# A change to a kernel

A Trainium2 kernel in raw Bass. Each change is traced through the code before it is run; then its result is given, and at the end why.

## The inputs

From the reference program:

~~~python
kernel_name = 'mk_perceiver_d2_seqx_r4_be23e5'
~~~

The reference program's inputs, by name, type and shape:

~~~text
x: float32 [32, 32, 256]
ctx_1024: float32 [32, 257, 256]
L0_xattn_w_q: float32 [256, 256]
L0_xattn_w_k: float32 [256, 256]
L0_xattn_w_v: float32 [256, 256]
L0_xattn_w_o: float32 [256, 256]
L0_xattn_b_o: float32 [256]
L0_attn_norm_w: float32 [256]
L0_attn_W_in: float32 [1024, 256]
L0_attn_conv_w: float32 [512, 1, 4]
L0_attn_conv_b: float32 [512]
L0_attn_W_x: float32 [192, 512]
L0_attn_W_dt: float32 [512, 64]
L0_attn_b_dt: float32 [512]
L0_attn_A_log: float32 [512, 64]
L0_attn_Dp: float32 [512]
L0_attn_W_out: float32 [256, 512]
L0_ffn_g1: float32 [256]
L0_ffn_g2: float32 [256]
L0_ffn_Wq: float32 [256, 256]
L0_ffn_Wkc: float32 [64, 256]
L0_ffn_Wvc: float32 [64, 256]
L0_ffn_Wo: float32 [256, 256]
L0_ffn_Wr: float32 [8, 256]
L0_ffn_expert_bias: float32 [8]
L0_ffn_sW1: float32 [256, 256]
L0_ffn_sW2: float32 [256, 256]
L0_ffn_sW3: float32 [256, 256]
L0_ffn_eW1: float32 [8, 256, 256]
L0_ffn_eW2: float32 [8, 256, 256]
L0_ffn_eW3: float32 [8, 256, 256]
L1_attn_Wq: float32 [256, 256]
L1_attn_Wk: float32 [256, 256]
L1_attn_Wv: float32 [256, 256]
L1_attn_conv_q: float32 [256, 4]
L1_attn_conv_k: float32 [256, 4]
L1_attn_conv_v: float32 [256, 4]
L1_attn_W_init: float32 [1, 16, 16, 16]
L1_attn_ln_gamma: float32 [16]
L1_attn_ln_beta: float32 [16]
L1_attn_Wg: float32 [256, 256]
L1_attn_Wo: float32 [256, 256]
L1_ffn_gate_w: float32 [256, 8]
L1_ffn_gate_b: float32 [8]
L1_ffn_w1: float32 [8, 256, 512]
L1_ffn_b1: float32 [8, 512]
L1_ffn_w2: float32 [8, 512, 256]
L1_ffn_b2: float32 [8, 256]
~~~

## The kernel

This version passes the check below. Parts that the changes do not touch are left out, as marked.

~~~python
from contextlib import ExitStack
import concourse.bass as bass
import numpy as np
from concourse import mybir
ALU = mybir.AluOpType
ACT = mybir.ActivationFunctionType
AX = mybir.AxisListType
F32 = mybir.dt.float32
BF16 = mybir.dt.bfloat16
U32 = mybir.dt.uint32
P = 128
B = 32
L = 32
T = B * L
D = 256
DC = D // P
HALF = 512
NH = T // HALF
TT = T // P
SK = 257
XH = 16
DK = D // XH
HPC = P // DK
DI = 512
IC = DI // P
NS = 64
KW = 4
E = 8
FH = 512
BIG = 1e30
NORMS = [(0, "xn", 2), (1, "mn", 2), (1, "mr", 0), (2, "fn", 2), (2, "fr", 0), (2, "f2", 0), (3, "dn", 2),
         (4, "tn", 2), (5, "gn", 2)]
DENSE = [(0, "xq", 4, 0, 4), (0, "xw", 4, 0, 0), (1, "mi", 8, 0, 8), (1, "mc", 8, 8, 0),
         (1, "mx", 6, 6, 0), (1, "md", 8, 8, 0), (1, "mz", 8, 8, 0),
         (1, "mo", 4, 0, 0), (2, "fq", 6, 0, 6), (2, "fw", 4, 0, 0), (4, "tp", 16, 16, 0), (4, "to", 4, 0, 0)]
SHARED = ([(0, f"slot_ctx{j}", f"x_ctx{j}", 16 * (B // 2)) for j in range(2)]
         + [(0, f"slot_row{j}", f"x_v2{j}", 16 * (B // 2)) for j in range(2)]
         + [(0, "tile_qblk", "x_qblk", DC * B), (0, "tile_norm", "x_norm", B), (0, "tile_rec", "x_rec", B)]
         + [(2, f"slot_wt{j}", f"fe_wt{j}", 32 * (E // 2 + j)) for j in range(2)]
         + [(3, f"slot_ctx{j}", f"d_ctx{j}", 16 * (TT // 2)) for j in range(2)]
         + [(3, f"slot_row{j}", f"d_out{j}", 16 * (TT // 2)) for j in range(2)]
         + [(3, "tile_qblk", "d_ms", TT), (3, "tile_norm", "d_tm", TT), (3, "tile_rec", "d_add", TT)]
         + [(5, f"slot_wt{j}", f"ge_wt{j}", 48 * (E // 2)) for j in range(2)])
class Sems:
    def __init__(self, nc, ctx, first):
        self.nc, self.ctx, self.made, self.base = nc, ctx, {}, {}
        self.count = {}
        for stage, n, means in NORMS:
            if stage >= first:
                for kind, events in (("in", 1), ("mean", means), ("xc", means), ("sq", NH), ("var", NH), ("sd", NH), ("rec", NH), ("bc", NH),
                                     ("out", NH if means else NH * DC)):
                    self.add(f"{n}_{kind}", f"norm_{kind}", events)
        for stage, n, groups, a, d in DENSE:
# ... lines 54 to 68 left out
    def at(self, name, n):
        return self[name], self.base.get(name, (name, 0))[1] + n
class Chain:
    def __init__(self, eng, sem):
        self.eng, self.sem, self.n = eng, sem, 0
    def link(self, ins):
        self.n += 1
        ins.then_inc(self.sem, 1)
        self.eng.wait_ge(self.sem, self.n)
    def step(self, ins):
        self.n += 1
        ins.then_inc(self.sem, 1)
    def sync(self):
        self.eng.wait_ge(self.sem, self.n)
def build(nc, A, out, first=0, last=5):
    ctx = ExitStack()
    with ctx:
        S = Sems(nc, ctx, first)
        ar = ctx.enter_context(nc.sbuf_tensor("arena", [P, 51 * 1024], F32))
        ps = ctx.enter_context(nc.psum_tensor("ps", [P, 8, HALF], F32))
# ... lines 89 to 107 left out
        EXTRA = 46 * K + 64
# ... lines 109 to 115 left out
        U = [view(2 * K * n, DC, T) for n in range(23)]
# ... lines 117 to 119 left out
        def load(sp, name, *pairs, shared=None):
            if shared:
                S.add(name, shared, 16 * len(pairs))
            for dst, src in pairs:
                sp.dma_start(dst, src).then_inc(S[name], 16)
            dma_n[name] = 16 * len(pairs)
        def half(v, c, h):
            return v[:, c, h * HALF:(h + 1) * HALF]
        def dense_pe(pe, name, groups, owners, banks):
            nb = len(banks)
            for g, (rows, pairs) in enumerate(groups):
                if g >= nb:
                    o = owners[g - nb]
                    pe.wait_ge(*S.at(f"{name}_ev_{o}", owners[:g - nb + 1].count(o)))
                for k, (lhsT, rhs) in enumerate(pairs):
                    dst = ps[0:rows, banks[g % nb], 0:rhs.shape[-1]]
                    last_mm = nc.tensor.matmul(dst, lhsT, rhs, start=(k == 0), stop=(k == len(pairs) - 1))
                last_mm.then_inc(S[f"{name}_mm"], 1)
        n_sd = view(CONST + 2040, TT)
        n_r = view(CONST + 2032, TT)
        def norm_pe(pe, name, src, sq, rms=False):
            if not rms:
# ... lines 142 to 146 left out
                pe.wait_ge(*S.at(f"{name}_xc", NH))
# ... lines 148 to 160 left out
        def norm_act(act, name, src, sq, eps_n, rms=False):
# ... lines 162 to 168 left out
            for h in range(NH):
                act.wait_ge(*S.at(f"{name}_var", h + 1))
                nc.scalar.activation(n_sd[:, 4 * h:4 * h + 4], ps[:, h, 4 * h:4 * h + 4], ACT.Sqrt,
                                     bias=eps[:, eps_n:eps_n + 1]).then_inc(S[f"{name}_sd"], 1)
        def norm_dve(ch, name, src, xc, dst, rms=False, gain=None):
            dve = ch.eng
            if not rms:
                for h in range(NH):
                    dve.wait_ge(*S.at(f"{name}_mean", h + 1))
                    sl = slice(h * HALF, (h + 1) * HALF)
                    nc.vector.tensor_tensor(xc[:, :, sl], src[:, :, sl],
                                            ps[:, h:h + 1, :].broadcast_to([P, DC, HALF]),
                                            ALU.subtract).then_inc(S[f"{name}_xc"], 1)
                dve.wait_ge(*S.at(f"{name}_xc", NH))
# ... lines 183 to 185 left out
            for h in range(NH):
                dve.wait_ge(*S.at(f"{name}_bc", h + 1))
                sl = slice(h * HALF, (h + 1) * HALF)
# ... lines 189 to 197 left out
            dve.wait_ge(*S.at(f"{name}_out", NH if gain is None else NH * DC))
# ... lines 199 to 220 left out
        def x_loads(sp):
# ... lines 222 to 230 left out
            sp.wait_ge(S["x_vlast"], 1)
# ... lines 232 to 241 left out
        def x_pe(pe):
# ... lines 243 to 251 left out
            mm.then_inc(S["x_vl"], 1)
# ... lines 253 to 279 left out
            def tail(b, j, i, vev):
                pe.wait_ge(S["x_norm"], b + 1)
                pe.wait_ge(S["x_vev"], vev)
                for t in range(3):
                    rows = min(P, SK - t * P)
# ... lines 285 to 290 left out
                for t in range(3):
                    pe.wait_ge(S[f"x_pt{t}ev"], b + 1)
                    for c in range(DC):
                        sl = slice(c * 256, (c + 1) * 256)
# ... lines 295 to 298 left out
                        mm = nc.tensor.matmul(ps[:, 7, sl], lhsT, rhs, start=(t == 0 and c == 0), stop=(t == 2),
                                              skip_group_check=True)
# ... lines 301 to 319 left out
        def x_act(act):
            act.wait_ge(S["ld_const"], dma_n["ld_const"])
            norm_act(act, "xn", Xn, Xo, 0)
            def keys(b, j):
                act.wait_ge(S["x_k"], b + 1)
                nc.scalar.copy(x0["kT"][j], ps[:, 4:6, 0:SK]).then_inc(S["x_kev"], 1)
            def exps(b, j):
                act.wait_ge(S["x_max"], b + 1)
                for g in range(4):
                    nc.scalar.activation(x0["p"][j][:, g, :], ps[:, g, 0:SK], ACT.Exp,
                                         bias=x0["st"][j][:, 0, g:g + 1],
                                         accum_out=x0["st"][j][:, 1, g:g + 1]).then_inc(S["x_exp"], 1)
            def turned(b):
                act.wait_ge(S["x_pt"], 3 * b + 1)
                act.wait_ge(S["x_or"], b + 1)
                nc.scalar.copy(x0["pT"][:, 0, :], ps[:, 4, :]).then_inc(S["x_pt0ev"], 1)
                act.wait_ge(S["x_pt"], 3 * b + 3)
                nc.scalar.copy(x0["pT2"][0:1, :], ps[0:1, 6, :]).then_inc(S["x_pt2ev"], 1)
# ... lines 338 to 351 left out
        def x_dve(ch):
# ... lines 353 to 361 left out
            dve.wait_ge(S["x_vl"], 1)
            nc.vector.tensor_copy(x0["vl"][0:B], ps[0:B, 0, 0:D]).then_inc(S["x_vlast"], 1)
# ... lines 364 to 436 left out
        m_xm = view(6 * K, IC, T)
        m_z = view(10 * K, IC, T)
        m_u = view(14 * K, IC, T)
        m_bb, m_cc, m_dt = view(18 * K, T), view(19 * K, T), view(40 * K + 512, T)
        m_part = bview(20 * K, 3, T)
        m_pick = bview(CONST + 1856, NS)
        m_delta = view(22 * K, IC, T)
        m_du = view(26 * K, IC, T)
# ... lines 445 to 447 left out
        m_cb = view(EXTRA + 2048, 2, HALF)
        m_win = view(42 * K, DC, 2 * DI)
        m_wx = view(38 * K, IC, 5 * 64)
        m_wdt = view(40 * K, DI)
        m_s = view(34 * K, IC, T)
        m_p = view(26 * K, IC, T)
        SM = CONST + 512
        m_wout = view(SM, IC, D)
        m_a = view(SM + 1024, IC, NS)
        m_cw = view(SM + 1280, IC, KW)
        m_cb1, m_dp, m_bdt, m_nw = (view(SM + 1296 + 4 * n, IC) for n in range(4))
        def m_load(sp):
            sp.wait_ge(*S.at("mn_in", 1))
            load(sp, "ld_m1", (m_nw[:, 0:DC], A["L0_attn_norm_w"]), (m_win, A["L0_attn_W_in"]))
            load(sp, "ld_m0", (m_cw, A["L0_attn_conv_w"]))
            load(sp, "ld_m", (m_cb1, A["L0_attn_conv_b"]), (m_dp, A["L0_attn_Dp"]), (m_bdt, A["L0_attn_b_dt"]),
                 (m_a, A["L0_attn_A_log"]), (m_wx, A["L0_attn_W_x"]),
                 (m_wdt[0:64], A["L0_attn_W_dt"]), (m_wout, A["L0_attn_W_out"]))
        MU = 2 * NS
        m_diag = view(EXTRA, IC, KW, P)
        def pair(v, cp, h):
# ... lines 469 to 506 stand in the diff
                    if not isinstance(nn, int) or nn >= 2:
                        pe.wait_ge(S[used], per * nn - per)
                    for part, lhsT in ((k, m_pick[:, bass.ds(n, 1)]), (2, identb[:, bass.ds(n + NS * k, 1)])):
                        mm = nc.tensor.matmul(ps[:, bank + par, :], lhsT.broadcast_to([P, P]),
                                              m_part[:, part, h * HALF:(h + 1) * HALF], start=(part == k), stop=(part == 2))
                    mm.then_inc(S[done], 1)
            def gather(w, n0, first_n, last_n):
                for cp in range(2):
                    pe.wait_ge(S["m_hc"], w + cp + 1)
                    for cc in range(2):
                        mm = nc.tensor.matmul(ps[:, 2 * cp + cc, :], ident,
                                              m_hc[:, 2 * n0 + cp, cc * HALF:(cc + 1) * HALF],
                                              start=first_n, stop=last_n, skip_group_check=True)
                    mm.then_inc(S["m_acc"], 1)
            for h in range(NH):
                o = NS * h
                if h:
                    pe.wait_ge(S["my_ev"], IC)
# ... lines 525 to 528 left out
                with pe.Fori(1, NS // 2 - 1) as i:
# ... lines 530 to 533 left out
                spread(o + NS - 1, NS - 1, 1, h)
                for n in range(NS - 3, NS):
                    gather(2 * (o + n), n % 2, False, n == NS - 1)
            pe.wait_ge(S["m_gate"], 4)
            pe.wait_ge(S["my_ev"], 2 * IC)
            dense_pe(pe, "mo", [(P, [(m_wout[:, k, m * P:(m + 1) * P], half(m_xm, k, h)) for k in range(IC)])
                                for m in range(DC) for h in range(NH)], "dddd", [4, 5, 6, 7])
        def m_act(act):
            act.wait_ge(S["ld_m0"], dma_n["ld_m0"])
            for c in range(IC):
                for j in range(KW):
                    nc.scalar.activation(m_diag[:, c, j, :], ident, ACT.Copy,
                                         scale=m_cw[:, c, j:j + 1]).then_inc(S["m_taps"], 1)
            norm_act(act, "mn", U[1], U[2], 0)
# ... lines 548 to 581 stand in the diff
                if not isinstance(nn, int) or nn >= 2:
                    act.wait_ge(S["m_hc"], 2 * nn - 2)
                nc.scalar.copy(m_cb[:, par, :], ps[:, 6 + par, :]).then_inc(S["m_cc"], 1)
            def decay(w, slot, cp, n, h):
                if not isinstance(w, int) or w >= 4:
                    act.wait_ge(S["m_hs"], w - 3)
                for cc in range(2):
                    c = 2 * cp + cc
                    nc.scalar.activation(
                        m_da[:, slot, cc * HALF:(cc + 1) * HALF].rearrange("p (b t) -> p b t", t=L)[:, :, 1:L],
                        half(m_delta, c, h).rearrange("p (b t) -> p b t", t=L)[:, :, 1:L], ACT.Exp,
# ... lines 593 to 601 stand in the diff
                    c_copy(o + n0, n0)
                with act.Fori(1, NS // 2) as i:
                    for n0 in range(2):
                        for cp in range(2):
                            decay(4 * i + (2 * o + 2 * n0 + cp), 2 * n0 + cp, cp, 2 * i + n0, h)
# ... lines 607 to 609 left out
        def m_dve(ch):
            dve = ch.eng
            norm_dve(ch, "mn", xT, U[1], U[1])
            signal("mr_in")
            dve.wait_ge(S["ld_m1"], dma_n["ld_m1"])
# ... lines 615 to 632 stand in the diff
                ch.link(nc.vector.tensor_scalar(p, e, LOG1P[-1], None, ALU.mult))
                for k in range(len(LOG1P) - 2, 0, -1):
                    ch.link(nc.vector.scalar_tensor_tensor(out=p, in0=p, scalar=LOG1P[k], in1=e,
# ... lines 636 to 641 stand in the diff
                dve.wait_ge(S["m_b"], nn + 1)
                for cp in range(2):
                    if not isinstance(w, int) or w >= 4:
                        dve.wait_ge(S["m_hc"], w + cp - 3)
                    nc.vector.tensor_tensor(two(m_h[:, 2 * n0 + cp, :]), pair(m_du, cp, h),
                                            ps[:, 4 + n0:5 + n0, :].broadcast_to([P, 2, HALF]),
                                            ALU.mult).then_inc(S["m_dbu"], 1)
            def scans(w, n0):
                for cp in range(2):
                    sl = 2 * n0 + cp
                    dve.wait_ge(S["m_dec"], 2 * w + 2 * cp + 2)
                    dve.wait_ge(S["m_dbu"], w + cp + 1)
                    nc.vector.tensor_tensor_scan(m_h[:, sl, :], m_da[:, sl, :], m_h[:, sl, :], 0.0,
                                                 ALU.mult, ALU.add).then_inc(S["m_hs"], 1)
            for h in range(NH):
                o = NS * h
# ... lines 658 to 661 left out
                with dve.Fori(1, NS // 2) as i:
# ... lines 663 to 666 left out
                for c in range(IC):
                    nc.vector.scalar_tensor_tensor(out=half(m_xm, c, h), in0=half(m_u, c, h),
# ... lines 669 to 671 left out
            for g in range(4):
                m, h = g // 2, g % 2
                dve.wait_ge(*S.at("mo_mm", g + 1))
                ch.link(nc.vector.tensor_tensor(half(xT, m, h), half(xT, m, h), ps[:, 4 + g, :], ALU.add))
        def m_pool(pool):
            pool.wait_ge(*S.at("mn_out", 2))
            nc.gpsimd.tensor_tensor(xT, xT, U[1], ALU.add).then_inc(S["m_res"], 1)
            nc.gpsimd.memset(m_da.rearrange("p a t -> p (a t)"), 0.0).then_inc(S["m_ready"], 1)
# ... lines 680 to 687 stand in the diff
                nc.gpsimd.tensor_tensor(m_du[:, :, sl], m_delta[:, :, sl], m_u[:, :, sl],
                                        ALU.mult).then_inc(S["m_dudone"], 1)
            def used(nn, w, n0):
                pool.wait_ge(S["m_cc"], nn + 1)
                for cp in range(2):
# ... lines 693 to 695 left out
                    nc.gpsimd.tensor_tensor(two(m_hc[:, 2 * n0 + cp, :]), two(m_h[:, 2 * n0 + cp, :]),
                                            m_cb[:, n0, :].unsqueeze(1).broadcast_to([P, 2, HALF]),
                                            ALU.mult).then_inc(S["m_hc"], 1)
            for h in range(NH):
                o = NS * h
                for n0 in range(2):
                    used(o + n0, 2 * (o + n0), n0)
                with pool.Fori(1, NS // 2) as i:
                    for n0 in range(2):
                        used(2 * i + (o + n0), 4 * i + 2 * (o + n0), n0)
                pool.wait_ge(S["my_ev"], IC * (h + 1))
                for cp in range(2):
                    nc.gpsimd.tensor_tensor(pair(m_xm, cp, h), pair(m_xm, cp, h), pair(m_z, cp, h),
# ... lines 709 to 724 left out
        def route_act(act, n, R, renorm):
            act.wait_ge(S[n + "_sub"], 1)
            nc.scalar.activation(R["pr"], R["lg"], ACT.Exp).then_inc(S[n + "_exp"], 1)
            if renorm:
                act.wait_ge(S[n + "_d"], 1)
                nc.scalar.activation(R["s"][:, 2, :], R["s"][:, 1, :], ACT.Exp).then_inc(S[n + "_e2"], 1)
        def route_dve(ch, n, R, renorm):
# ... lines 732 to 739 left out
            v.tensor_tensor(R["lg"], R["lg"], over_e(R["s"][:, 0, :]), ALU.subtract).then_inc(S[n + "_sub"], 1)
# ... lines 741 to 752 left out
            if renorm:
                v.tensor_tensor(R["s"][:, 1, :], w2, w1, ALU.subtract).then_inc(S[n + "_d"], 1)
# ... lines 755 to 766 left out
        def route_parts(ch, n, R):
            rest, part = R["cT"], R["part"]
            ch.eng.wait_ge(S[n + "_zero"], 1)
            for k in range(3):
                ins = nc.vector.tensor_copy(part[0:E, k, :], rest[0:E, :])
                if k == 2:
                    ins.then_inc(S[n + "_part"], 1)
# ... lines 774 to 907 left out
        def f_act(act):
# ... lines 909 to 915 left out
            for t in range(TT + 1):
                if t < TT:
                    act.wait_ge(S["f_max"], t + 1)
                    for hd in range(4):
                        nc.scalar.activation(f_S[t % 2][:, hd, :], f_S[t % 2][:, hd, :], ACT.Exp,
                                             bias=f_st[t % 2][:, 0, hd:hd + 1],
                                             accum_out=f_st[t % 2][:, 1, hd:hd + 1]).then_inc(S["f_exp"], 1)
                if t >= 1:
# ... lines 924 to 926 left out
                    nc.scalar.copy(f_pT[(t - 1) % 2], ps[:, 4 + (t - 1) % 2, :]).then_inc(S["f_ptev"], 1)
# ... lines 928 to 930 left out
            def gate(r, f):
# ... lines 932 to 934 left out
                nc.scalar.activation(f_sa[:, f, :], ps[:, 4, :], ACT.Silu).then_inc(S["fe_sa"], 1)
# ... lines 936 to 940 left out
        def f_dve(ch):
# ... lines 942 to 946 left out
            for g in range(6):
                dve.wait_ge(*S.at("fq_mm", g + 1))
                dst = half(f_q, g // 2, g % 2) if g < 4 else f_k[:, (g - 4) * HALF:(g - 3) * HALF]
# ... lines 950 to 980 left out
            def product(v, r, h, f, e):
                dve.wait_ge(S["fe_sa"], r + 1)
                dve.wait_ge(S["fe_ab"], 2 * r + 2)
                nc.vector.tensor_tensor(f_sb, f_sa[:, f, :], ps[:, 5, :], ALU.mult).then_inc(S["fe_sb"], 1)
                dve.wait_ge(S["fe_sb"], r + 1)
                if not isinstance(v, int) or v >= 2:
                    dve.wait_ge(S["fe_w2"], v - 1)
                if e:
                    dve.wait_ge(S["fe_c"], v - 1)
                    ins = nc.vector.tensor_tensor(f_h[h][:, f, :], f_sb, ps[:, 6 + h, :], ALU.mult)
                else:
                    ins = nc.vector.tensor_copy(f_h[h][:, f, :], f_sb)
                ins.then_inc(S["fe_h"], 1)
                dve.wait_ge(S["fe_h"], r + 1)
# ... lines 995 to 1023 left out
        d_m2 = U[3]
# ... lines 1025 to 1030 left out
        d_bb = view(40 * K, TT)
# ... lines 1032 to 1044 left out
        def d_load(sp):
# ... lines 1046 to 1064 left out
            def rows(g, j):
                sp.dma_start(d_ct[j][0:RT], A["ctx_rows"][:, bass.ds(g * SL, SL)]).then_inc(S[f"d_rows{j}"], 16)
            sp.wait_ge(S["d_choice"], 2 * L)
            rows(0, 0)
            rows(1, 1)
            with sp.Fori(1, TT // 2) as i:
                for j in range(2):
                    sp.wait_ge(S["d_exp"], 2 * i + j - 1)
                    rows(2 * i + j, j)
        def d_pe(pe):
            norm_pe(pe, "dn", xT, U[2])
            pe.wait_ge(S["d_tsq"], 1)
            for g in range(TT):
                for k in range(DC):
                    mm = nc.tensor.matmul(ps[:, 4, g:g + 1], U[2][:, k, g * P:(g + 1) * P], ones[:, 0:1],
                                          start=(k == 0), stop=(k == 1))
            mm.then_inc(S["d_bb"], 1)
            def tile(g, j, i):
                pe.wait_ge(S["d_xs"], g + 1)
# ... lines 1084 to 1086 left out
                for bi in range(SL):
                    own = slice(bi * SK, (bi + 1) * SK)
                    dst = ps[32 * bi:32 * bi + 32, j, 0:SK]
                    for k in range(DC):
                        nc.tensor.matmul(dst, d_xs[j][:, k, 32 * bi:32 * bi + 32], d_ctx[j][:, k, own],
# ... lines 1092 to 1094 left out
                    mm = nc.tensor.matmul(dst, ones, d_ss[j][:, own], start=False, stop=True)
# ... lines 1096 to 1101 left out
            for n in range(L):
                pe.wait_ge(S["d_v"], n + 1)
                j = L - 1 - n
                for t, rows in enumerate(ROWS):
                    mm = nc.tensor.transpose(
                        ps[0:rows, t, :].bitcast(BF16)[:, j * B:(j + 1) * B],
                        d_V[0:B, j, t * RT:t * RT + rows],
# ... lines 1109 to 1136 left out
        def d_act(act):
            norm_act(act, "dn", U[1], U[2], 0)
            act.wait_ge(*S.at("dn_out", 2))
            nc.scalar.activation(U[2], U[1], ACT.Square).then_inc(S["d_tsq"], 1)
# ... lines 1141 to 1157 left out
            for t, rows in enumerate(ROWS):
                nc.scalar.copy(d_M[0:rows, t].rearrange("p b j -> p j b"),
                               ps[0:rows, t, :].bitcast(BF16).rearrange("p (j b) -> p j b", j=L)).then_inc(S["d_mev"], 1)
            act.wait_ge(S["d_mev"], 3)
            def path(g, j):
                nc.scalar.copy(d_ms[j][0:RT].rearrange("p t (b q) -> p t b q", q=L),
                               d_M[0:RT, :, bass.ds(g * SL, SL), :]).then_inc(S["d_ms"], 1)
            def evict(g, j):
# ... lines 1166 to 1168 left out
                nc.scalar.copy(d_tm[j], ps[:, 4 + j, 0:D]).then_inc(S["d_tm"], 1)
# ... lines 1170 to 1178 left out
                    path(2 * i + j + 2, j)
            evict(TT - 2, 0)
            evict(TT - 1, 1)
        def d_dve(ch):
            dve = ch.eng
            norm_dve(ch, "dn", xT, U[1], U[1])
            nc.vector.tensor_scalar(d_m2, U[1], -2.0, None, ALU.mult).then_inc(S["d_m2"], 1)
            dve.wait_ge(S["d_bb"], 1)
            ch.link(nc.vector.tensor_copy(d_bb, ps[:, 4, 0:TT]))
            def clip(g, j):
                dve.wait_ge(S["d_ab"], g + 1)
                if not isinstance(g, int) or g >= 2:
                    dve.wait_ge(*S.at(f"d_out{j}", 8 * (g - j)))
                nc.vector.tensor_scalar(d_dt[j], ps[:, j, 0:SK], d_bb[:, bass.ds(g, 1)], 0.0, ALU.add,
                                        ALU.max).then_inc(S["d_clip"], 1)
# ... lines 1194 to 1201 left out
            ch.link(nc.vector.memset(R[:, 0, :], BIG))
            ch.link(nc.vector.memset(R[:, 0, 0:1], 0.0))
            ch.link(nc.vector.memset(R[:, 1:L + 1, 0:1], BIG))
            ch.link(nc.vector.memset(up[:, :, 0:1], 0.0))
            ch.link(nc.vector.memset(E_, 0.0))
            ch.link(nc.vector.memset(VD[:, 1, 0:1], 0.0))
            ch.link(nc.vector.memset(E_[:, 0:1], 1.0))
            dve.wait_ge(S["d_back"], 16)
            def choice(j, part):
# ... lines 1211 to 1213 left out
                dst, src = ((up, R[:, j + 1, 0:SK]), (dg, R[:, j, 0:SK]))[part]
                nc.vector.tensor_tensor(dst[:, j, IP - 1:0:-1], src, least[:, j, :], ALU.is_le).then_inc(S["d_choice"], 1)
# ... lines 1216 to 1233 left out
            ch.link(nc.vector.memset(d_M[64:96, 2].rearrange("p b j -> p (b j)"), 0.0))
# ... lines 1235 to 1260 left out
            def add(g, j):
                dve.wait_ge(S["d_tr"], g + 1)
                dst = xT[:, :, bass.ds(g * P, P)]
                nc.vector.tensor_tensor(dst, dst, ps[:, 6 + j, 0:D].rearrange("p (c j) -> p c j", c=DC),
# ... lines 1265 to 1269 left out
        def d_pool(pool):
            def slot(g, j):
                if not isinstance(g, int) or g >= 2:
                    pool.wait_ge(S["d_ab"], g - 1)
                nc.gpsimd.tensor_copy(d_xs[j], d_m2[:, :, bass.ds(g * P, P)]).then_inc(S["d_xs"], 1)
                pool.wait_ge(S["d_sq"], g + 1)
                nc.gpsimd.tensor_tensor(d_ss[j], d_sq[j][:, 0, :], d_sq[j][:, 1, :], ALU.add).then_inc(S["d_ss"], 1)
            pool.wait_ge(S["d_m2"], 1)
            slot(0, 0)
            slot(1, 1)
            with pool.Fori(1, TT // 2) as i:
                for j in range(2):
                    slot(2 * i + j, j)
        t_raw = [U[2], U[3], U[4]]
        t_g = U[5]
# ... lines 1285 to 1294 left out
        t_cw = view(37 * K + 384, 3, DC, KW)
# ... lines 1296 to 1299 left out
        def t_load(sp):
            sp.wait_ge(*S.at("tn_in", 1))
            load(sp, "ld_t", *((t_w[n], A["L1_attn_W" + x]) for n, x in enumerate("qkvgo")), (t_cw, A["L1_attn_conv"]),
                 (t_W0, A["L1_attn_W_init"]), (t_tril, A["c_tril"]),
                 (t_gam, A["L1_attn_ln_gamma"]), (t_bet, A["L1_attn_ln_beta"]), shared="loads")
        def t_pe(pe):
# ... lines 1306 to 1308 left out
            dense_pe(pe, "tp", [(P, [(t_w[n][:, k, m * P:(m + 1) * P], half(U[1], k, h)) for k in range(DC)])
                                for n in range(4) for m in range(DC) for h in range(NH)], "a" * 16, list(range(8)))
# ... lines 1311 to 1317 left out
            mm.then_inc(S["t_ss"], 1)
# ... lines 1319 to 1345 left out
            for t in range(TT):
# ... lines 1347 to 1350 left out
                for c in range(DC):
                    nc.tensor.matmul(ps[:, 4 + t % 2, c * P:(c + 1) * P], t_x[0][:, c, t * P:(t + 1) * P],
                                     t_W0[:, c, :], start=True, stop=False, skip_group_check=True)
                    for hd in range(HPC * c, HPC * (c + 1)):
                        if hd % 4 == 0:
                            pe.wait_ge(S["t_mask"], 4 * t + hd // 4 + 1)
                        mm = nc.tensor.matmul(ps[:, 4 + t % 2, hd * DK:(hd + 1) * DK], t_S[t % 2][:, hd, :],
                                              t_v[:, t, hd * DK:(hd + 1) * DK], start=False,
                                              stop=True, skip_group_check=True)
# ... lines 1360 to 1367 left out
            dense_pe(pe, "to", [(P, [(t_w[4][:, k, m * P:(m + 1) * P], half(t_x[0], k, h)) for k in range(DC)])
                                for m in range(DC) for h in range(NH)], "dddd", [4, 5, 6, 7])
        def t_act(act):
            norm_act(act, "tn", U[1], U[2], 0)
            for g in range(16):
                n, m, h = g // 4, (g // 2) % 2, g % 2
                act.wait_ge(*S.at("tp_mm", g + 1))
                dst = (t_raw + [t_g])[n]
                nc.scalar.copy(half(dst, m, h), ps[:, g % 8, :]).then_inc(S["tp_ev_a"], 1)
            for n in range(6):
                act.wait_ge(S["t_conv"], n + 1)
                x = t_x[n // 2][:, n % 2, :]
                nc.scalar.activation(x, x, ACT.Silu).then_inc(S["t_silu"], 1)
            for n in range(4):
                act.wait_ge(S["t_silu"], n + 1)
                nc.scalar.activation(t_sq[n // 2][:, n % 2, :], t_x[n // 2][:, n % 2, :],
                                     ACT.Square).then_inc(S["t_sq"], 1)
            act.wait_ge(S["t_ss"], 1)
            nc.scalar.activation(t_ns[:, 0, :], ps[:, 4, 0:2 * P], ACT.Sqrt, bias=eps[:, 3:4]).then_inc(S["t_root"], 1)
            for n in range(4):
                act.wait_ge(S["t_vT"], n + 1)
                nc.scalar.copy(t_v[:, 2 * n:2 * n + 2, :].rearrange("p a b -> p (a b)"), ps[:, 4 + (n + 1) % 4, :])\
                    .then_inc(S["t_vev"], 1)
            for t in range(TT):
                act.wait_ge(S["t_om"], t + 1)
                nc.scalar.copy(t_o[:, t, :], ps[:, 4 + t % 2, 0:D]).then_inc(S["t_oev"], 1)
# ... lines 1394 to 1396 left out
            nc.scalar.activation(t_st[:, 1, :], t_st[:, 0, :], ACT.Sqrt, bias=eps[:, 0:1],
                                 scale=1.0 / DK).then_inc(S["t_sd"], 1)
        def t_dve(ch):
            dve, ln = ch.eng, ch.link
# ... lines 1401 to 1403 left out
            for n in range(6):
# ... lines 1405 to 1407 left out
                x3, y3 = (z.rearrange("p (b t) -> p b t", t=L) for z in (x, y))
                ln(v.scalar_tensor_tensor(out=y, in0=x, scalar=t_cw[:, w, c, KW - 1:KW], in1=x,
                                          op0=ALU.mult, op1=ALU.add))
                for s in range(1, KW):
                    ins = v.scalar_tensor_tensor(out=y3[:, :, s:], in0=x3[:, :, :L - s],
                                                 scalar=t_cw[:, w, c, KW - 1 - s:KW - s], in1=y3[:, :, s:],
                                                 op0=ALU.mult, op1=ALU.add)
                    if s < KW - 1:
                        ln(ins)
                ins.then_inc(S["t_conv"], 1)
            dve.wait_ge(S["t_root"], 1)
            ln(v.reciprocal(t_ns[:, 1, :], t_ns[:, 0, :]))
            v.tensor_copy(t_rep.rearrange("p n t (h d) -> p (n t h) d", d=DK),
                          t_ns[:, 1, :].unsqueeze(2).broadcast_to([P, 2 * P, DK])).then_inc(S["t_rn"], 1)
            for g in range(8):
                x = half(t_x[g // 4], (g // 2) % 2, g % 2)
                dve.wait_ge(S["t_nrm"], g + 1)
                v.tensor_tensor(x, x, ps[:, g % 4, :], ALU.mult).then_inc(S["t_qk"], 1)
# ... lines 1426 to 1441 left out
            v.tensor_tensor(o4, o4, wide(t_st[:, 1, :]), ALU.subtract).then_inc(S["t_cen"], 1)
# ... lines 1443 to 1450 left out
            for g in range(4):
                v.tensor_tensor(half(t_x[0], g // 2, g % 2), ps[:, g, :], half(t_g, g // 2, g % 2),
                                ALU.mult).then_inc(S["t_gate"], 1)
            for g in range(4):
                dve.wait_ge(*S.at("to_mm", g + 1))
                ln(v.tensor_tensor(half(xT, g // 2, g % 2), half(xT, g // 2, g % 2), ps[:, 4 + g, :], ALU.add))
# ... lines 1457 to 1486 left out
        def g_pe(pe):
# ... lines 1488 to 1512 left out
            for m in range(DC):
                for h in range(NH):
                    nc.tensor.matmul(ps[:, 2 * m + h, :], g_b2[0:E, m * P:(m + 1) * P],
                                     f_R["cT"][0:E, h * HALF:(h + 1) * HALF], start=True, stop=False,
                                     skip_group_check=True)
# ... lines 1518 to 1530 left out
        def g_act(act):
            norm_act(act, "gn", U[1], U[2], 0)
            route_act(act, "gr", f_R, False)
            def relu(r, f, j):
# ... lines 1535 to 1537 left out
                nc.scalar.activation(g_sa[:, f % 2, :], ps[:, 4 + f % 2, :], ACT.Relu,
                                     bias=g_b1[j][:, f:f + 1]).then_inc(S["ge_sa"], 1)
# ... lines 1540 to 1547 left out
        def g_dve(ch):
# ... lines 1549 to 1553 left out
            def product(v, h):
                dve.wait_ge(S["ge_c"], v + 1)
                if not isinstance(v, int) or v >= 2:
                    dve.wait_ge(S["ge_w2"], v - 1)
                for f in range(FC):
                    dve.wait_ge(S["ge_sa"], 4 * v + f + 1)
                    nc.vector.tensor_tensor(g_h[h][:, f, :], g_sa[:, f % 2, :], ps[:, 6 + h, :],
                                            ALU.mult).then_inc(S["ge_h"], 1)
# ... lines 1562 to 1614 left out
def constants():
# ... lines 1616 to 1631 left out
    sl = np.repeat(slopes.reshape(4, 4), L, axis=1)
# ... lines 1633 to 1709 left out
~~~

## The check

Each version is built for the chip and then run in the instruction-level simulator with its race detector on. The run must end, and the outputs must be finite and agree with the reference within bounds. A version can fail by a data race, a semaphore race, a deadlock, NaN or inf, wrong values, a read of memory that it has not written, or a refusal by the build. The simulator fills memory that was never written with NaN and refuses most reads of bytes that still belong to an earlier tile.

## Change 1, to the kernel above

~~~diff
--- before.py
+++ after.py
@@ -469,38 +469,45 @@
             return v[:, 2 * cp:2 * cp + 2, h * HALF:(h + 1) * HALF]
         def two(v):
             return v.rearrange("p (c t) -> p c t", c=2)
+        def z_bank(g):
+            return IC * (g // IC) + (g + 3) % IC
         def m_pe(pe):
             norm_pe(pe, "mn", xT, U[2])
             norm_pe(pe, "mr", U[1], U[2], rms=True)
             pe.wait_ge(*S.at("mr_out", 4))
             pe.wait_ge(S["ld_m1"], dma_n["ld_m1"])
             dense_pe(pe, "mi", [(P, [(m_win[:, k, m * P:(m + 1) * P], half(U[2], k, h)) for k in range(DC)])
-                                for m in range(IC) for h in range(NH)], "d" * 8, list(range(8)))
+                                for h in range(NH) for m in range(IC)], "d" * 8, list(range(8)))
+            def product(bank, rows, pairs, done):
+                for k, (lhsT, rhs) in enumerate(pairs):
+                    mm = nc.tensor.matmul(ps[0:rows, bank, :], lhsT, rhs, start=(k == 0), stop=(k == len(pairs) - 1))
+                mm.then_inc(S[done], 1)
             pe.wait_ge(S["m_taps"], IC * KW)
-            for g in range(8):
-                c, h = g // 2, g % 2
-                pe.wait_ge(*S.at("mi_ev_d", g + 1))
-                x3 = half(m_xm, c, h).rearrange("p (b t) -> p b t", t=L)
-                y3 = ps[:, g, :].rearrange("p (b t) -> p b t", t=L)
-                for s in range(KW):
-                    mm = nc.tensor.matmul(y3[:, :, s:], m_diag[:, c, KW - 1 - s, :], x3[:, :, :L - s],
-                                          start=(s == 0), stop=(s == KW - 1), skip_group_check=True)
-                mm.then_inc(S["mc_mm"], 1)
-            pe.wait_ge(*S.at("ld_m", dma_n["ld_m"]))
-            pe.wait_ge(*S.at("mc_ev_a", 8))
-            dense_pe(pe, "mx", [(r, [(m_wx[:, k, o:o + r], half(m_u, k, h)) for k in range(IC)])
-                                for o, r in ((0, 64), (64, P), (64 + P, P)) for h in range(NH)], "a" * 6, list(range(6)))
-            pe.wait_ge(*S.at("mx_ev_a", 6))
-            dense_pe(pe, "md", [(P, [(m_wdt[0:64, m * P:(m + 1) * P], m_dt[0:64, h * HALF:(h + 1) * HALF])])
-                                for m in range(IC) for h in range(NH)], "a" * 8, [4, 5, 6, 7, 0, 1, 2, 3])
+            for h in range(NH):
+                for c in range(IC):
+                    g = IC * h + c
+                    pe.wait_ge(*S.at("mi_ev_d", g + 1))
+                    x3 = half(m_xm, c, h).rearrange("p (b t) -> p b t", t=L)
+                    y3 = ps[:, g, :].rearrange("p (b t) -> p b t", t=L)
+                    for s in range(KW):
+                        mm = nc.tensor.matmul(y3[:, :, s:], m_diag[:, c, KW - 1 - s, :], x3[:, :, :L - s],
+                                              start=(s == 0), stop=(s == KW - 1), skip_group_check=True)
+                    mm.then_inc(S["mc_mm"], 1)
+                pe.wait_ge(*S.at("ld_m", dma_n["ld_m"]))
+                pe.wait_ge(*S.at("mc_ev_a", IC * h + IC))
+                for n, (o, r) in enumerate(((0, 64), (64, P), (64 + P, P))):
+                    product(IC * h + n, r, [(m_wx[:, k, o:o + r], half(m_u, k, h)) for k in range(IC)], "mx_mm")
+                pe.wait_ge(*S.at("mx_ev_a", 3 * h + 1))
+                for m in range(IC):
+                    if m == 1:
+                        pe.wait_ge(*S.at("mx_ev_a", 3 * h + 3))
+                    product(IC * h + (m + 3) % IC, P, [(m_wdt[0:64, m * P:(m + 1) * P],
+                                                        m_dt[0:64, h * HALF:(h + 1) * HALF])], "md_mm")
             for g in range(8):
                 m, h = g // 2 + IC, g % 2
                 pe.wait_ge(*S.at("md_ev_a", g + 1))
-                for k in range(DC):
-                    mm = nc.tensor.matmul(ps[:, (4 + g) % 8, :], m_win[:, k, m * P:(m + 1) * P], half(U[2], k, h),
-                                          start=(k == 0), stop=(k == 1))
-                mm.then_inc(S["mz_mm"], 1)
-            pe.wait_ge(S["m_parts"], 2)
+                product(z_bank(g), P, [(m_win[:, k, m * P:(m + 1) * P], half(U[2], k, h)) for k in range(DC)], "mz_mm")
+            pe.wait_ge(S["m_parts"], 2 * NH)
             pe.wait_ge(*S.at("mz_ev_a", 8))
             def spread(nn, n, par, h):
                 for k, (bank, done, used, per) in enumerate(((4, "m_b", "m_dbu", 2), (6, "m_c", "m_cc", 1))):
@@ -548,34 +555,29 @@
             act.wait_ge(*S.at("mn_out", 2))
             norm_act(act, "mr", U[1], U[2], 1, rms=True)
             act.wait_ge(*S.at("ld_m", dma_n["ld_m"]))
-            for g in range(8):
-                c, h = g // 2, g % 2
-                act.wait_ge(*S.at("mc_mm", g + 1))
-                nc.scalar.activation(half(m_u, c, h), ps[:, g, :], ACT.Silu,
-                                     bias=m_cb1[:, c:c + 1]).then_inc(S["mc_ev_a"], 1)
-            for g in range(6):
-                act.wait_ge(*S.at("mx_mm", g + 1))
-                h = g % 2
-                if g < 2:
-                    ins = nc.scalar.copy(m_dt[0:64, h * HALF:(h + 1) * HALF], ps[0:64, g, :])
-                else:
-                    ins = nc.scalar.copy((m_bb, m_cc)[g // 2 - 1][:, h * HALF:(h + 1) * HALF], ps[:, g, :])
-                ins.then_inc(S["mx_ev_a"], 1)
-            for g in range(8):
-                m, h = g // 2, g % 2
-                act.wait_ge(*S.at("md_mm", g + 1))
-                nc.scalar.activation(half(m_delta, m, h), ps[:, (4 + g) % 8, :], ACT.Relu,
-                                     bias=m_bdt[:, m:m + 1]).then_inc(S["m_relu"], 1)
-                nc.scalar.activation(half(m_s, m, h), ps[:, (4 + g) % 8, :], ACT.Abs,
-                                     bias=m_bdt[:, m:m + 1]).then_inc(S["md_ev_a"], 1)
             nc.scalar.activation(m_a, m_a, ACT.Exp).then_inc(S["m_ea"], 1)
-            act.wait_ge(*S.at("md_ev_a", 8))
             for h in range(NH):
-                sl = m_s[:, :, h * HALF:(h + 1) * HALF]
-                nc.scalar.activation(sl, sl, ACT.Exp, scale=-1.0).then_inc(S["m_e"], 1)
+                sl = slice(h * HALF, (h + 1) * HALF)
+                for c in range(IC):
+                    g = IC * h + c
+                    act.wait_ge(*S.at("mc_mm", g + 1))
+                    nc.scalar.activation(half(m_u, c, h), ps[:, g, :], ACT.Silu,
+                                         bias=m_cb1[:, c:c + 1]).then_inc(S["mc_ev_a"], 1)
+                for n, dst in enumerate((m_dt[0:64, sl], m_bb[:, sl], m_cc[:, sl])):
+                    act.wait_ge(*S.at("mx_mm", 3 * h + n + 1))
+                    nc.scalar.copy(dst, ps[0:dst.shape[0], IC * h + n, :]).then_inc(S["mx_ev_a"], 1)
+                for m in range(IC):
+                    act.wait_ge(*S.at("md_mm", IC * h + m + 1))
+                    bank = ps[:, IC * h + (m + 3) % IC, :]
+                    nc.scalar.activation(half(m_delta, m, h), bank, ACT.Relu,
+                                         bias=m_bdt[:, m:m + 1]).then_inc(S["m_relu"], 1)
+                    nc.scalar.activation(half(m_s, m, h), bank, ACT.Abs,
+                                         bias=m_bdt[:, m:m + 1]).then_inc(S["md_ev_a"], 1)
+                act.wait_ge(*S.at("md_ev_a", IC * h + IC))
+                nc.scalar.activation(m_s[:, :, sl], m_s[:, :, sl], ACT.Exp, scale=-1.0).then_inc(S["m_e"], 1)
             for g in range(8):
                 act.wait_ge(*S.at("mz_mm", g + 1))
-                nc.scalar.activation(half(m_z, g // 2, g % 2), ps[:, (4 + g) % 8, :], ACT.Silu)\
+                nc.scalar.activation(half(m_z, g // 2, g % 2), ps[:, z_bank(g), :], ACT.Silu)\
                     .then_inc(S["mz_ev_a"], 1)
             def c_copy(nn, par):
                 act.wait_ge(S["m_c"], nn + 1)
@@ -593,9 +595,9 @@
                         scale=m_a[:, c, bass.ds(n, 1)]).then_inc(S["m_dec"], 1)
             act.wait_ge(S["m_ready"], 1)
             act.wait_ge(S["m_neg"], 1)
-            act.wait_ge(S["m_delta"], 2)
             for h in range(NH):
                 o = NS * h
+                act.wait_ge(S["m_delta"], h + 1)
                 for n0 in range(2):
                     for cp in range(2):
                         decay(2 * (o + n0) + cp, 2 * n0 + cp, cp, n0, h)
@@ -615,18 +617,11 @@
             norm_dve(ch, "mr", None, U[1], U[2], rms=True, gain=m_nw)
             for g in range(8):
                 dve.wait_ge(*S.at("mi_mm", g + 1))
-                nc.vector.tensor_copy(half(m_xm, g // 2, g % 2), ps[:, g, :]).then_inc(S["mi_ev_d"], 1)
+                nc.vector.tensor_copy(half(m_xm, g % IC, g // IC), ps[:, g, :]).then_inc(S["mi_ev_d"], 1)
             ch.link(nc.vector.tensor_tensor(m_pick, identb[:, 0:NS], identb[:, NS:P], ALU.add))
-            dve.wait_ge(*S.at("mx_ev_a", 6))
-            lower, upper = slice(0, NS), slice(NS, P)
-            for k, (v, rows) in enumerate(((m_bb, lower), (m_cc, upper))):
-                ch.link(nc.vector.tensor_copy(m_part[:, k, :], v))
-                ch.link(nc.vector.tensor_tensor(v[rows], v[rows], m_part[rows, k, :], ALU.subtract))
-                ch.link(nc.vector.tensor_copy(m_part[rows, k, :], v[rows]))
-                ch.link(nc.vector.tensor_tensor(v[rows], v[rows], m_part[rows, k, :], ALU.subtract))
-                nc.vector.tensor_copy(m_part[rows, 2, :], v[rows]).then_inc(S["m_parts"], 1)
             dve.wait_ge(S["m_ea"], 1)
             nc.vector.tensor_scalar(m_a, m_a, -1.0, None, ALU.mult).then_inc(S["m_neg"], 1)
+            lower, upper = slice(0, NS), slice(NS, P)
             for h in range(NH):
                 e, p = (v[:, :, h * HALF:(h + 1) * HALF] for v in (m_s, m_p))
                 dve.wait_ge(S["m_e"], h + 1)
@@ -636,6 +631,14 @@
                                                            op0=ALU.add, op1=ALU.mult))
                 nc.vector.scalar_tensor_tensor(out=p, in0=p, scalar=LOG1P[0], in1=e,
                                                op0=ALU.add, op1=ALU.mult).then_inc(S["m_log"], 1)
+                dve.wait_ge(*S.at("mx_ev_a", 3 * h + 3))
+                sl = slice(h * HALF, (h + 1) * HALF)
+                for k, (v, rows) in enumerate(((m_bb, lower), (m_cc, upper))):
+                    ch.link(nc.vector.tensor_copy(m_part[:, k, sl], v[:, sl]))
+                    ch.link(nc.vector.tensor_tensor(v[rows, sl], v[rows, sl], m_part[rows, k, sl], ALU.subtract))
+                    ch.link(nc.vector.tensor_copy(m_part[rows, k, sl], v[rows, sl]))
+                    ch.link(nc.vector.tensor_tensor(v[rows, sl], v[rows, sl], m_part[rows, k, sl], ALU.subtract))
+                    nc.vector.tensor_copy(m_part[rows, 2, sl], v[rows, sl]).then_inc(S["m_parts"], 1)
             dve.wait_ge(S["m_delta"], 2)
             dve.wait_ge(S["m_ready"], 1)
             def inputs_of(nn, w, n0, h):
@@ -680,8 +683,7 @@
             for h in range(NH):
                 sl = slice(h * HALF, (h + 1) * HALF)
                 pool.wait_ge(S["m_log"], h + 1)
-                if h == 0:
-                    pool.wait_ge(S["m_relu"], 8)
+                pool.wait_ge(S["m_relu"], IC * h + IC)
                 nc.gpsimd.tensor_tensor(m_delta[:, :, sl], m_delta[:, :, sl], m_p[:, :, sl],
                                         ALU.add).then_inc(S["m_delta"], 1)
                 pool.wait_ge(S["m_delta"], h + 1)
~~~

### Trace

**Step 1. Hunks in order.**
- `z_bank(g)` is new: g=0..7 gives banks 3,0,1,2,7,4,5,6.
- `m_pe`: `mi` goes h-major. The conv (`mc`), `mx` and `md` products are now interleaved per half h, through a new `product` that increments `mx_mm`, `md_mm` and `mz_mm`. The `m_parts` wait becomes `2 * NH`.
- `m_act`: `m_a` Exp moves to the front. Silu (`mc_ev_a`), the copies (`mx_ev_a`), Relu/Abs (`m_relu`, `md_ev_a`) and Exp (`m_e`) run per half. z reads `z_bank(g)`.
- `m_act` decay: the wait `m_delta` 2 becomes h+1.
- `m_dve`: the `mi` eviction indices change, and the part split moves per half behind the log polynomial.
- `m_pool`: the `m_relu` wait becomes `IC * h + IC`.
- Neither `Sems`, `DENSE` nor `SHARED` is touched.

**Step 2. `mi` order and eviction.** Group g=4h+m goes to bank g. DVE writes `half(m_xm, g % IC, g // IC)`: g=0 is (0,0), g=5 is (1,1), g=7 is (3,1). The conv takes g=4h+c, waits for `mi_ev_d` g+1 and reads `half(m_xm, c, h)`, which is the same tile. The bank it overwrites has been read by that eviction. Producer and consumer agree.

**Step 3. PSUM banks of `mx`, `md` and z.** Half 0: `mx` writes banks 0,1,2 after `mc_ev_a` 4, when Silu has read banks 0..3. `md` m=0 uses bank 3, free by the same wait, and needs `m_dt`, covered by `mx_ev_a` 3h+1. m=1,2,3 use banks 0,1,2 after `mx_ev_a` 3h+3. Half 1 is the same on banks 4..7. z group g takes `z_bank(g)`, the bank of `md` product g, after `md_ev_a` g+1; the Relu before that Abs is on the same in-order ScalarE queue. The bank plan is sound if each wait means its own name's count.

**Step 4. What does a count such as `S.at("mx_mm", 1)` mean?** The printed code: `return self[name], self.base.get(name, (name, 0))[1] + n`. A name therefore may have a base added to its wait value. `Sems` keeps `self.count`, and registers norms with `self.add(f"{n}_{kind}", f"norm_{kind}", events)`, that is, a name, a shared semaphore and a number of events. `xn`, `mn`, `mr` and so on share one semaphore per kind and are told apart by running totals. The next loop is `for stage, n, groups, a, d in DENSE:`, unpacking three event counts per name: products, ScalarE evictions, DVE evictions.

The body of that loop is left out. What is printed: `(1, "mi", 8, 0, 8), (1, "mc", 8, 8, 0), (1, "mx", 6, 6, 0), (1, "md", 8, 8, 0), (1, "mz", 8, 8, 0)`, in exactly the execution order of the old code, and every wait on these names goes through `S.at`, while stage-local names such as `m_b` use plain `S[...]`. Event totals for a name serve a base. The reading that fits is one semaphore for all `_mm`, one for all `_ev_a` and one for all `_ev_d`, each name offset by the events of the names before it.

**Step 5. Does the old order satisfy those bases?** Let B be the `_mm` count before `mi` and C the `_ev_a` count before `mc`. Bases for `_mm`: mi B, mc B+8, mx B+16, md B+22, mz B+30. Bases for `_ev_a`: mc C, mx C+8, md C+14, mz C+22. The old code finished each name before starting the next, on PE and on ScalarE, so every running total met its base.

**Step 6. The new order, by hand.**
- PE issues eight `mi` groups: `_mm` = B+8. DVE evicts.
- h=0 conv, c=0..3: `_mm` = B+9..B+12. ScalarE waits `mc_mm` 1..4 = B+9..B+12. All are met, and its four Silu bring `_ev_a` to C+4.
- PE waits `mc_ev_a` IC*0+4 = C+4. Met.
- PE issues the three `mx` products: `_mm` = B+13, B+14, B+15.
- ScalarE next waits `mx_mm` 3*0+0+1, that is B+16+1 = B+17. The semaphore stands at B+15.
- PE next waits `mx_ev_a` 1, that is C+8+1 = C+9. The semaphore stands at C+4.

Can anyone else raise these? `_mm` comes from PE, which is blocked; `_ev_a` comes from ScalarE, which is blocked. The missing four `mc` products of h=1 lie behind PE's wait in its own stream, and their Silu behind ScalarE's. Neither wait can ever be met: a cycle, on every schedule.

**Step 7. Would a middle trip have been reached some other way?** No. The block comes at h=0, before any `md` product, so the values of h=1 (`mc_mm` 5 = B+13, which `mx` would have met wrongly) are never tested. A wait that passes too early is thus latent, but the stop precedes it.

**Step 8. Remaining places.**
- `m_a` Exp: `m_a` arrives with `ld_m`, waited for on the line before. `m_ea`, then `m_neg`, then decay stays ordered.
- DVE part split: waits `mx_ev_a` 3h+3, which would also be offset. Four `m_parts` increments in all match `2 * NH`. Each half touches only its `sl` columns of `m_bb`, `m_cc` and `m_part`.
- Pool: `m_relu` 4 covers the four `m_delta` tiles of half 0, 8 those of half 1. `m_du` shares 26K with `m_p`, but half h of it is written after `m_delta` h+1, when that half of `m_p` has been read.
- Decay of half 0 after `m_delta` 1 reads only half 0 of `m_delta`. The placement of `m_da` is left out.
- The new `copy` destination `m_dt[0:64, sl]` has 64 rows, and `ps[0:dst.shape[0], ...]` matches it.

**Step 9. Weighing.** Data flow and banks hold up under per-name counts. The fault is that interleaving `mc`, `mx` and `md` breaks the cumulative bases that `S.at` adds, with `DENSE` unchanged. The forecast is that PE stops at `mx_ev_a` and ScalarE at `mx_mm` in half 0, each needing the other. The remaining doubt is the left-out body of the `DENSE` loop: were each name given its own semaphore, the version would likely pass.

Verdict before the run: it deadlocks (chance of passing: 21 in 100).

### Result

The version deadlocked.

~~~text
DeadlockException: Deadlock detected!
simulate(): machine quiescent with 64 timeline(s) still parked — deadlock:
  core 0 I-124: parked on SemWait { wait: SyncWait { sync_type: semaphore, id: 110, ant_name: Some("norm_in"), wait_mode: sem_ge_imm, wait_value: Some(4), wait_reg: None }, receive_overhead_ns: 0 }
  core 0 I-2305: parked on SemWait { wait: SyncWait { sync_type: semaphore, id: 134, ant_name: Some("dense_mm"), wait_mode: sem_ge_imm, wait_value: Some(25), wait_reg: None }, receive_overhead_ns: 8 }
  core 0 I-3172: parked on SemWait { wait: SyncWait { sync_type: semaphore, id: 151, ant_name: Some("m_log"), wait_mode: sem_ge_imm, wait_value: Some(1), wait_reg: None }, receive_overhead_ns: 8 }
[cut]
~~~

## Trying a fix

Step 6 found it. With B = 8, the `groups` of `xq` and `xw`, its B+17 is I-2305's `dense_mm` wait for 25. I-3172's `m_log` wait for 1 lies downstream; the message is cut before any `dense_ev_a` line. The counts must follow the interleaved halves.

~~~diff
--- before.py
+++ after.py
@@ -472,4 +472,6 @@
         def z_bank(g):
             return IC * (g // IC) + (g + 3) % IC
+        def m_turn(h, n):
+            return (2 * IC + 3) * h + n
         def m_pe(pe):
             norm_pe(pe, "mn", xT, U[2])
@@ -495,11 +497,11 @@
                     mm.then_inc(S["mc_mm"], 1)
                 pe.wait_ge(*S.at("ld_m", dma_n["ld_m"]))
-                pe.wait_ge(*S.at("mc_ev_a", IC * h + IC))
+                pe.wait_ge(*S.at("mc_ev_a", m_turn(h, IC)))
                 for n, (o, r) in enumerate(((0, 64), (64, P), (64 + P, P))):
                     product(IC * h + n, r, [(m_wx[:, k, o:o + r], half(m_u, k, h)) for k in range(IC)], "mx_mm")
-                pe.wait_ge(*S.at("mx_ev_a", 3 * h + 1))
+                pe.wait_ge(*S.at("mc_ev_a", m_turn(h, IC + 1)))
                 for m in range(IC):
                     if m == 1:
-                        pe.wait_ge(*S.at("mx_ev_a", 3 * h + 3))
+                        pe.wait_ge(*S.at("mc_ev_a", m_turn(h, IC + 3)))
                     product(IC * h + (m + 3) % IC, P, [(m_wdt[0:64, m * P:(m + 1) * P],
                                                         m_dt[0:64, h * HALF:(h + 1) * HALF])], "md_mm")
@@ -561,12 +563,12 @@
                 for c in range(IC):
                     g = IC * h + c
-                    act.wait_ge(*S.at("mc_mm", g + 1))
+                    act.wait_ge(*S.at("mc_mm", m_turn(h, c + 1)))
                     nc.scalar.activation(half(m_u, c, h), ps[:, g, :], ACT.Silu,
                                          bias=m_cb1[:, c:c + 1]).then_inc(S["mc_ev_a"], 1)
                 for n, dst in enumerate((m_dt[0:64, sl], m_bb[:, sl], m_cc[:, sl])):
-                    act.wait_ge(*S.at("mx_mm", 3 * h + n + 1))
+                    act.wait_ge(*S.at("mc_mm", m_turn(h, IC + n + 1)))
                     nc.scalar.copy(dst, ps[0:dst.shape[0], IC * h + n, :]).then_inc(S["mx_ev_a"], 1)
                 for m in range(IC):
-                    act.wait_ge(*S.at("md_mm", IC * h + m + 1))
+                    act.wait_ge(*S.at("mc_mm", m_turn(h, IC + 3 + m + 1)))
                     bank = ps[:, IC * h + (m + 3) % IC, :]
                     nc.scalar.activation(half(m_delta, m, h), bank, ACT.Relu,
@@ -574,5 +576,5 @@
                     nc.scalar.activation(half(m_s, m, h), bank, ACT.Abs,
                                          bias=m_bdt[:, m:m + 1]).then_inc(S["md_ev_a"], 1)
-                act.wait_ge(*S.at("md_ev_a", IC * h + IC))
+                act.wait_ge(*S.at("mc_ev_a", m_turn(h, 2 * IC + 3)))
                 nc.scalar.activation(m_s[:, :, sl], m_s[:, :, sl], ACT.Exp, scale=-1.0).then_inc(S["m_e"], 1)
             for g in range(8):
@@ -632,5 +634,5 @@
                 nc.vector.scalar_tensor_tensor(out=p, in0=p, scalar=LOG1P[0], in1=e,
                                                op0=ALU.add, op1=ALU.mult).then_inc(S["m_log"], 1)
-                dve.wait_ge(*S.at("mx_ev_a", 3 * h + 3))
+                dve.wait_ge(*S.at("mc_ev_a", m_turn(h, IC + 3)))
                 sl = slice(h * HALF, (h + 1) * HALF)
                 for k, (v, rows) in enumerate(((m_bb, lower), (m_cc, upper))):
~~~

Each half makes 4 + 3 + 4 = 11 increments on both shared counts, so `m_turn` numbers them from the base of `mc` in issue order. Two halves end at 22, leaving the base of `mz` right. The unchanged `md_ev_a` waits of the z loop ask C+15 to C+22, enough for every bank. The risk is a race hidden behind the deadlock, perhaps in the left-out placement of `m_da` with the earlier decay; the printed data flow makes that unlikely. Chance of passing: 88 in 100.

The patched version passed the check.

The pass confirms that numbering both shared counts by `m_turn` cures the deadlock, and no hidden race showed; the patched version was not run on a chip. That `_ev_a` shares one count was a guess at left-out lines, and the pass fits it. The interleaving stays. For z groups 0 to 3 the kept `md_ev_a` waits name later events than needed, but PE has already waited for C+18, so those four add no order.

## Why change 1 failed

`at` adds a base to each count, and the base is the events of the names that stand earlier in `DENSE`. With increments in table order such a wait names its own event; in another order it may name a different one. The earlier kernel finished all of `mc` before `mx`, and all of `mx` before `md`, so each base was met.

A chip would hang too: the waits are unsatisfiable, and the Trainium skill's page "Debugging Trainium Hangs" lists an unsatisfiable set of semaphore waits as a cause of hangs.

The trace in hindsight. The forecast was right, and step 6 decided it. Step 4 had to infer the shared semaphore, since the body of the `DENSE` loop is left out; the name `dense_mm` and the value in the message settle that for `_mm`, and with it the doubt in step 9. The PE wait, C+9 with C = 0, is not in the printed part of the message and is inferred by the same rule.

To carry over. When work under names that share a semaphore through cumulative bases is interleaved, add the events of every earlier name in the table to each wait's count, and compare the sum with the increments made up to the event that the wait is for; finishing half of one name before starting the next moves the two apart, and the wait may then hang or pass too early.
